# A change to a kernel

A Trainium2 kernel in raw Bass. Each change is traced through the code before it is run; then its result is given, and at the end why.

## The inputs

From the reference program:

~~~python
kernel_name = 'mk_decoder_postln_d2_seqx_r8_6ccbb5'
~~~

The reference program's inputs, by name, type and shape:

~~~text
x: float32 [4, 512, 128]
ctx_1024: float32 [4, 154, 128]
L0_attn_W_qkv: float32 [128, 384]
L0_attn_q_scale: float32 [128]
L0_attn_k_scale: float32 [128]
L0_attn_W_out: float32 [128, 128]
L0_xattn_Wq: float32 [128, 128]
L0_xattn_bq: float32 [128]
L0_xattn_Wk: float32 [128, 128]
L0_xattn_bk: float32 [128]
L0_xattn_Wv: float32 [128, 128]
L0_xattn_bv: float32 [128]
L0_xattn_Wo: float32 [128, 128]
L0_xattn_bo: float32 [128]
L0_ffn_gate_w: float32 [128, 8]
L0_ffn_gate_b: float32 [8]
L0_ffn_expert_w: float32 [8, 128, 128]
L0_ffn_expert_b: float32 [8, 128]
L1_attn_Wq: float32 [128, 128]
L1_attn_bq: float32 [128]
L1_attn_Wk: float32 [128, 128]
L1_attn_bk: float32 [128]
L1_attn_Wv: float32 [128, 128]
L1_attn_bv: float32 [128]
L1_attn_Wo: float32 [128, 128]
L1_attn_bo: float32 [128]
L1_xattn_Wq: float32 [128, 8, 128]
L1_xattn_Wkv: float32 [128, 8, 256]
L1_xattn_Wproj: float32 [8, 128, 128]
L1_xattn_b_proj: float32 [128]
L1_ffn_w_gate: int32 [384, 128]
L1_ffn_w_up: int32 [384, 128]
L1_ffn_w_down: int32 [128, 384]
~~~

## The kernel

This version passes the check below. Parts that the changes do not touch are left out, as marked.

~~~python
from contextlib import ExitStack
import numpy as np
import concourse.bass as bass
from concourse import mybir
F32 = mybir.dt.float32
BF16 = mybir.dt.bfloat16
I32 = mybir.dt.int32
ALU = mybir.AluOpType
ACT = mybir.ActivationFunctionType
AX = mybir.AxisListType
P = 128
B, S, D = 4, 512, 128
NB = S // P
H, HD = 16, 8
NQ = H // 4
C = 154
CR = C - P
CP = P + 32
XH = 8
E = 8
HID = 384
HC = HID // P
HEAD_SCALE = float(HD) ** -0.5
X_SCALE = float(D) ** -0.5
LN_EPS, QK_EPS = 1e-5, 1e-6
MASKED = -1e30
Q_PARTS = [0, 0, 0, 1, 1, 2]
K_PARTS = [0, 1, 2, 0, 1, 0]
SPLIT_ROWS = 96
MAX_ROW = 96
DVE_BLOCKS, ACT_BLOCKS = (0, 1), (2, 3)
TWO_ONES = float(np.array([0x3F803F80], np.uint32).view(np.float32)[0])
BANKS = {
    "S": (0, 1), "ST": (2, 3), "PV": (4,),
    "mT": (5,), "cT": (5,), "ctxT": (5,), "out": (4,), "x0T": (4,), "x1T": (4,),
    "xk": (2,), "xv": (3,), "xq": (1,), "qkv": (0, 1, 2, 3), "qkT": (0, 1),
    "wT": (6, 7), "wM": (6, 7),
    "x2T": (5,), "gate": (6,), "gT": (5,), "mb": (6,), "ex": (6, 7),
    "x3T": (5,), "lk": (6,), "lq": (7,), "lv": (5,), "kp": (6,), "A": (7,), "KV": (5,),
    "lo": (6, 7), "G": (6, 7), "Vm": (6, 7), "Vr": (6, 7),
    "x4T": (5,), "XS": (6, 7), "PT": (5,), "PR": (5,), "XO": (6, 7), "XOT": (6,),
    "x5T": (5,), "hid": (6, 7), "down": (6,),
}
WEIGHT = {}
SELF_PIECES = []
for pair in (0, 2):
    SELF_PIECES += [[(0, pair, 3)], [(0, pair + 1, 3)],
                    [(0, pair, 2), (384, pair, 0)], [(0, pair + 1, 2), (384, pair + 1, 0)],
                    [(0, pair, 1), (256, pair + 1, 1)]]
SELF_T_PIECES = ([[(0, h, 0)] for h in range(4)]
                 + [[(0, h, 1), (384, h, 3)] for h in range(4)]
                 + [[(0, h, 2), (256, h + 1, 2)] for h in (0, 2)])
PV_PARTS = ((0,), (1, 3), (2,))
# ... lines 54 to 73 stand in the diff
            if i == 3 and t >= 2:
# ... lines 75 to 81 stand in the diff
def finish_steps(b, a):
    yield b, "ctxT", a
    yield b, "out", a
    yield b, "moments", a
    yield b, "norm", a
def prep_steps(b):
    yield b, "x0T", 0
    for n in range(NB):
        yield b, "qkv", n
    yield b, "qk_moments"
# ... lines 92 to 98 stand in the diff
    yield finish[0]
    yield from prep[1:3]
    yield finish[1]
    yield from prep[3:5]
    yield finish[2]
    yield from prep[5:6]
    yield finish[3]
# ... lines 106 to 124 stand in the diff
    for n in range(SETUP_PRODUCTS):
        yield 0, "wM", n
def context_steps(b):
    for n in range(XH // 2):
        yield b, "G", n
    for n in range(2):
        yield b, "Vm", n
    yield b, "Vr"
def rest_steps(b):
    yield b, "x2T", 2
    yield b, "gate"
    yield b, "gate_logits"
    yield b, "ex", 0
    yield b, "gate_exps"
    yield b, "ex", 1
    yield b, "gates"
    for n in range(NB):
        yield b, "combine", n
        if n == 0:
            yield b, "gT"
        if n + 1 < NB:
            yield b, "ex", 2 * n + 2
            yield b, "ex", 2 * n + 3
    yield b, "mb"
    yield b, "moments", 2
    yield b, "norm", 2
    yield b, "x3T", 3
    yield b, "lk"
    yield b, "lq"
    yield b, "lv"
    yield b, "phi", 1
    yield b, "phi", 0
    yield b, "kp"
    yield b, "A"
    yield b, "KV"
    yield b, "lo", 0
    yield b, "lo", 1
# ... lines 162 to 168 left out
    for u in range(2 * NB + 2):
        if u < 2 * NB:
            yield b, "XS", 2 * u
        if 1 <= u <= 2 * NB:
            yield b, "sums", u - 1
        if u < 2 * NB:
            yield b, "XS", 2 * u + 1
        if u >= 2:
            yield b, "PT", u - 2
            yield b, "PR", u - 2
        if u == NB + 1:
            yield b, "XO", 0
    yield b, "XO", 1
    yield b, "XOT"
    yield b, "moments", 4
    yield b, "norm", 4
    yield b, "x5T", 5
    for c in range(HC):
        yield b, "hid", 2 * c
        yield b, "hid", 2 * c + 1
        yield b, "gated", c
    yield b, "down"
    yield b, "moments", 5
    yield b, "norm", 5
def places(steps):
    ends, at = [], 0.0
    for step in steps:
        at += WEIGHT.get(f"{step[1]} {step[2]}" if len(step) > 2 else step[1],
                         WEIGHT.get(step[1], 1.0))
        ends.append(at)
    return [end / at for end in ends]
def merged(a, b):
    a, b = list(a), list(b)
    row = [(at, 0, step) for at, step in zip(places(a), a)]
    row += [(at, 1, step) for at, step in zip(places(b), b)]
    row.sort(key=lambda entry: entry[:2])
# ... lines 205 to 211 stand in the diff
        elif b:
            yield from merged(attentions(b), rest_steps(b - 1))
        else:
            first = list(attentions(b))
            cut = first.index((0, "PV", 0, NQ - 1, 2))
            yield from merged(first[:cut], setup_steps())
            yield from first[cut:]
def plan(steps):
    place, count, turn = {}, [0] * 8, {}
    for step in steps:
        banks = BANKS.get(step[1])
        if banks is None:
            continue
        if step[1] == "PV":
            if step[4] != 2:
                continue
            step = step[:4]
        n = turn.get(step[1], 0)
        turn[step[1]] = n + 1
        bank = banks[n % len(banks)]
        place[step] = bank, count[bank]
        count[bank] += 1
    return place
def build(nc, x, ctx_1024, L0_attn_W_qkv, L0_attn_q_scale, L0_attn_k_scale, L0_attn_W_out,
          L0_xattn_Wq, L0_xattn_bq, L0_xattn_Wk, L0_xattn_bk, L0_xattn_Wv, L0_xattn_bv,
          L0_xattn_Wo, L0_xattn_bo, L0_ffn_gate_w, L0_ffn_gate_b, L0_ffn_expert_w,
          L0_ffn_expert_b, L1_attn_Wq, L1_attn_bq, L1_attn_Wk, L1_attn_bk, L1_attn_Wv,
          L1_attn_bv, L1_attn_Wo, L1_attn_bo, L1_xattn_Wq, L1_xattn_Wkv, L1_xattn_Wproj,
          L1_xattn_b_proj, L1_ffn_w_gate, L1_ffn_w_up, L1_ffn_w_down, out):
    steps = list(schedule())
    place = plan(steps)
    with ExitStack() as stack:
        def sb(name, shape, dt=F32):
            return stack.enter_context(nc.sbuf_tensor(name, shape, dt))
        def sem(name):
            return stack.enter_context(nc.semaphore(name))
        psum = stack.enter_context(nc.psum_tensor("psum", [P, 8, 512], F32))
        bank_filled = [sem(f"bank_filled{n}") for n in range(8)]
        bank_drained = [sem(f"bank_drained{n}") for n in range(8)]
        def bank(key):
            return psum[:, place[key][0], :]
        def filled(eng, key):
            k, n = place[key]
            eng.wait_ge(bank_filled[k], n + 1)
            return psum[:, k, :]
        def drained(eng, key):
            k, n = place[key]
# ... lines 259 to 267 stand in the diff
        wqkv = REST[:, 0:3 * D]
        xw_raw = within(REST, 3 * D, 2, D)
        ones, bvb = within(REST, 5 * D, 2, P)[:, 0, :], within(REST, 5 * D, 2, P)[:, 1, :]
        ident = sb("ident", [P, P])
        identb = sb("identb", [P, P], BF16)
        power = sb("power", [P, 8])
        zero = sb("zero", [P, 1])
        causal = sb("causal", [P, P])
        maskS = sb("maskS", [P, P], BF16)
        maskT = sb("maskT", [P, P], BF16)
        X0 = sb("X0", [P, 2, NB, D])
        X = {n: sb(name, [P, NB, D]) for n, name in ((1, "X1"), (2, "X2"), (3, "X35"), (4, "X4"))}
        X[5] = X[3]
        XB = [sb("XB_attn", [P, NB, D]), sb("XB_rest", [P, NB, D])]
        Y = [sb("Y_attn", [P, NB, D]), sb("Y_rest", [P, NB, D])]
        xT = {n: sb(name, [P, S]) for n, name in ((0, "xT01"), (2, "xT24"), (3, "xT35"))}
        xT |= {1: xT[0], 4: xT[2], 5: xT[3]}
        stats = [sb(f"stats{n}", [P, NB, 6]) for n in range(2)]
        moments = [sb(f"moments{n}", [P, NB, 2]) for n in range(2)]
        rstd = [sb(f"rstd{n}", [P, NB]) for n in range(2)]
        shift = [sb(f"shift{n}", [P, NB]) for n in range(2)]
        qkstats = sb("qkstats", [P, NB, 2, 6])
        qkmoments = sb("qkmoments", [P, NB, 2, 2])
        qkrstd = sb("qkrstd", [P, NB, 2])
        qkshift = sb("qkshift", [P, NB, 2])
        wqkv_p = sb("wqkv_p", [P, 3 * D])
        cols = sb("cols", [P, 16])
        COL = {n: i for i, n in enumerate(
            ("q_scale", "k_scale", "xbq", "xbk", "lbq", "lbk", "lbv", "bproj"))}
        QS, XBQ = 8, 9
        def col(i):
            i = COL.get(i, i)
            return cols[:, i:i + 1]
        wout = sb("wout", [P, D])
        Q6 = [sb(f"Q6_{n}", [P, H, S], BF16) for n in range(2)]
        K6 = [sb("K6_0", [P, H, S], BF16), sb("K6_1", [P, H, CP], BF16)]
        EX = sb("EX", [P, 10, 512])
# ... lines 305 to 327 left out
        VXR = sb("VXR", [P, NQ, P])
        nmax = sb("nmax", [P, 4, NB])
        nrest = sb("nrest", [P, 16])
        mparts = sb("mparts", [P, 2, 3, 16], BF16)
        mrows = sb("mrows", [48, 2, P], BF16)
# ... lines 333 to 336 left out
        cx = sb("cx", [P, B, D])
        cxr = sb("cxr", [CR, B, D])
        cT = sb("cT", [P, B, CP])
# ... lines 340 to 364 left out
        GP = sb("GP", [P, XH * C + 2 * 4 * CP])
        G = GP[:, 0:XH * C].rearrange("p (h c) -> p h c", h=XH)
        XP = GP[:, XH * C:].rearrange("p (n c) -> p n c", n=2)
        nxmax = sb("nxmax", [P, 2, 4])
        xsum = sb("xsum", [P, 2, 4])
        xrs = sb("xrs", [P, 2, 4])
        fT = sb("fT", [P, 3, HID])
        raw = Q6[1][:, :, :].rearrange("p h t -> p (h t)").bitcast(F32)
        rq = raw[:, 0:XH * D].rearrange("p (h e) -> p h e", h=XH)
        rkv = raw[:, XH * D:3 * XH * D].rearrange("p (h e) -> p h e", h=XH)
        wp = raw[:, 3 * XH * D:4 * XH * D].rearrange("p (h e) -> p h e", h=XH)
        whT = [within(GP, 0, XH, D), within(GP, XH * D, XH, D), VM]
        ff = [t[:, :, :].rearrange("p n d -> p (n d)")[:, 0:HID] for t in (X[3], X[4], XB[1])]
        def words(t):
            return t.rearrange("p h t -> p (h t)").bitcast(F32)
        x_loaded = [sem(f"x_loaded{b}") for b in range(B)]
        qkv_loaded = sem("qkv_loaded")
        early_loaded = sem("early_loaded")
        late_loaded = sem("late_loaded")
        zero_ready = sem("zero_ready")
        consts_ready = sem("consts_ready")
        zeros_ready = sem("zeros_ready")
        key_zeros_ready = sem("key_zeros_ready")
        late_zeros_ready = sem("late_zeros_ready")
        wqkv_ready = sem("wqkv_ready")
        x0_weights_ready = sem("x0_weights_ready")
        bias_cols_ready = sem("bias_cols_ready")
        ff_ready = sem("ff_ready")
        bvb_ready = sem("bvb_ready")
        eb_loaded = sem("eb_loaded")
        dve_step = sem("dve_step")
        pool_step = sem("pool_step")
        v_copied = sem("v_copied")
        qk_stats_ready = sem("qk_stats_ready")
        qk_rstd_ready = sem("qk_rstd_ready")
        qk_shift_ready = sem("qk_shift_ready")
# ... lines 401 to 407 stand in the diff
        rstd_ready = [sem(f"rstd_ready{n}") for n in range(6)]
        x_ready = [None] + [sem(f"x_ready{n}") for n in range(1, 7)]
        xb_ready = [sem("xb_ready0"), sem("xb_ready1")]
        gate_shifted = sem("gate_shifted")
        gate_exps = sem("gate_exps")
        gates_ready = sem("gates_ready")
        phi_clamped = sem("phi_clamped")
        phi_exps = sem("phi_exps")
        phi_ready = sem("phi_ready")
        vaug_ready = sem("vaug_ready")
        xmax_ready = sem("xmax_ready")
        xrs_ready = sem("xrs_ready")
        xp_ready = sem("xp_ready")
        pads_ready = sem("pads_ready")
        htanh_ready = sem("htanh_ready")
        q_cleared = sem("q_cleared")
        stored = sem("stored")
        N_EARLY, N_LATE = 16, 13
        QK_DMAS = len(Q_PARTS) + len(K_PARTS)
        def parts_sent(eng, b):
            if b == 1:
                eng.wait_ge(ff_ready, 1)
            elif b:
                eng.wait_ge(qk_placed[1], 16 * QK_DMAS * (b - 1))
        block = stack.enter_context(nc.Block())
        @block.sync
        def _(sp):
            def row(vec):
                return vec.rearrange("(o d) -> o d", o=1).partition_broadcast(P)
            def column(vec):
                return vec.rearrange("(d o) -> d o", o=1)
            def head_column(vec):
                return vec.rearrange("(h d) -> d h", d=HD)
            def load_x(b):
                sp.dma_start(X0[:, b % 2, :, :], x[b].rearrange("(n p) d -> p n d", p=P)
                             ).then_inc(x_loaded[b], 16)
# ... lines 444 to 473 left out
                 L1_ffn_w_up.rearrange("(c p) d -> p c d", p=P)),
                (fi[:, 2, :], L1_ffn_w_down),
            ]
            assert len(late) == N_LATE
            for dst, src in early:
                sp.dma_start(dst, src, allow_slow_non_contiguous=True).then_inc(early_loaded, 16)
            def load(those):
                for dst, src in those:
                    sp.dma_start(dst, src).then_inc(late_loaded, 16)
            load(late[:-3])
            def place_parts(a, b, w):
                if b == 0:
                    if w == 0:
                        sp.wait_ge(q_cleared if a else zeros_ready, 1)
                    else:
                        sp.wait_ge(late_zeros_ready if a else key_zeros_ready, 1)
                n = C if a and w else S
                if b:
                    filled(sp, (b - 1, "ST", a, NQ - 1, T_UNITS[a] - 1))
                to = (Q6, K6)[w][a]
                for part in range(3):
                    sp.wait_ge(part_ready[a][part], 2 * b + 1 + (w if a == 0 else 1 - w))
                    for s, slot_part in enumerate((Q_PARTS, K_PARTS)[w]):
                        if slot_part == part:
                            sp.dma_start(to[HD * s:HD * s + HD, :, 0:n],
                                         ((xkparts if w else xparts)[:, part, 0:n] if a else
                                          parts[:, w, part, 0:n])
                                         ).then_inc(qk_placed[a], 16)
            def qkT(b, w):
                place_parts(0, b, w)
                if b == 0 and w == 1:
                    drained(sp, (0, "qkT", 1))
                    load(late[-3:])
            def mT(b, a, g):
                drained(sp, (b, "mT", a, g))
                for p in range(3):
# ... lines 510 to 516 stand in the diff
                    load_x(b + 2)
            def norm(b, n):
                if n == 5:
                    sp.wait_ge(x_ready[6], NB * (b + 1))
                    sp.dma_start(out[b].rearrange("(n p) d -> p n d", p=P), XB[1][:, :, :]
                                 ).then_inc(stored, 16)
            def wT(b, n):
                if n == 0:
                    sp.wait_ge(late_zeros_ready, 1)
                    for m in range(NB):
                        sp.dma_start(eb[E * m:E * m + E, m, :], L0_ffn_expert_b
                                     ).then_inc(eb_loaded, 16)
            load_x(1)
            work = {"qkT": qkT, "xk": lambda b: place_parts(1, b, 1),
                    "xq": lambda b: place_parts(1, b, 0), "mT": mT, "moments": moments_,
                    "norm": norm, "wT": wT}
            for b, what, *at in steps:
                if what in work:
                    work[what](b, *at)
            sp.wait_ge(stored, 16 * B)
        @block.gpsimd
        def _(pool):
            done = [0]
            def step(ins):
                ins.then_inc(pool_step, 1)
                done[0] += 1
                pool.wait_ge(pool_step, done[0])
            nc.gpsimd.memset(zero[:, :], 0.0).then_inc(zero_ready, 1)
            nc.gpsimd.memset(power[:, :], -0.5)
            step(nc.gpsimd.memset(ones, 1.0))
            step(nc.gpsimd.affine_select(out=ident[:, :], in_=ones, pattern=[[-1, P]],
                                         compare_op=ALU.is_equal, fill=0.0, base=0,
                                         channel_multiplier=1))
            nc.gpsimd.tensor_copy(identb[:, :], ident[:, :])
            step(nc.gpsimd.affine_select(out=causal[:, :], in_=ones, pattern=[[1, P]],
                                         compare_op=ALU.is_ge, fill=0.0, base=0,
                                         channel_multiplier=-1))
# ... lines 554 to 620 left out
            for b, what, *at in steps:
                if what in work:
                    work[what](b, *at)
        @block.tensor
        def _(pe):
# ... lines 626 to 642 left out
            def to_features(key, src):
                transposes(key, [(P * n, src[:, n, :]) for n in range(NB)])
            def x_T(b, n):
                if n == 0:
                    pe.wait_ge(x_loaded[b], 16)
                    src = X0[:, b % 2, :, :]
                else:
                    pe.wait_ge(x_ready[n], NB * (b + 1))
                    src = X[n]
                to_features((b, f"x{n}T", n), src)
            def qkv(b, n):
                if n == 0:
                    drained(pe, (b, "x0T", 0))
                    if b == 0:
                        pe.wait_ge(wqkv_ready, 1)
                key = (b, "qkv", n)
                fills_(mm(fill(key)[:, 0:3 * D], xT[0][:, P * n:P * n + P], wqkv_p[:, :]), key)
            def qkT(b, w):
                if w == 0:
                    for n in range(NB):
                        drained(pe, (b, "qkv", n))
                to_features((b, "qkT", w), qkn[:, w, :, :])
            def scores(b, a, g, u):
                if g == u == 0:
                    if b == a == 0:
                        pe.wait_ge(zeros_ready, 1)
                    pe.wait_ge(qk_placed[a], 16 * QK_DMAS * (b + 1))
                key = (b, "S", a, g, u)
                to = fill(key)
                for at, h, q in PIECES[a][u]:
                    n = C if a else P * (q + 1)
                    last = mm(to[:, at:at + n], Q6[a][0:SPLIT_ROWS, 4 * g + h, P * q:P * q + P],
                              K6[a][0:SPLIT_ROWS, 4 * g + h, 0:n], start=True, stop=bool(a))
                    if not a:
                        last = mm(to[:, at + n - P:at + n], identb[:, :], maskS[:, :],
                                  start=False, stop=True)
# ... lines 679 to 685 stand in the diff
                    for h in range(4):
                        last = mm(to[32 * h:32 * h + 32, :], K6[1][:, 4 * g + h, P:CP],
                                  Q6[1][:, 4 * g + h, :], start=True, stop=True)
                elif a:
                    last = mm(to, K6[1][:, 4 * g + u, 0:P], Q6[1][:, 4 * g + u, :],
                              start=True, stop=True)
                else:
                    for at, h, k in SELF_T_PIECES[u]:
                        n = S - P * k
                        mm(to[:, at:at + n], K6[0][:, 4 * g + h, P * k:P * k + P],
                           Q6[0][:, 4 * g + h, P * k:S], start=True, stop=False)
                        last = mm(to[:, at:at + P], identb[:, :], maskT[:, :],
                                  start=False, stop=True)
                fills_(last, key)
            def values(b, a, g, part):
                key = (b, "PV", a, g)
                if part == 0 or a:
                    fill(key)
                to = bank(key)
                if a:
                    drained(pe, (b, "ST", 1, g, 4))
                    if g == 0:
                        drained(pe, (b, "xv"))
                    at = 5 * (g % 2)
                    for h in range(4):
                        mm(to[32 * h:32 * h + 32, :], VX[:, 4 * g + h, :], EX[:, at + h, :],
                           start=True, stop=False, skip_group_check=True)
                    fills_(mm(to, VXR[:, g, :], EX[:, at + 4, :], start=False, stop=True,
                              skip_group_check=True), key)
                    return
                drained(pe, (b, "ST", 0, g, (3, 7, 9)[part]))
                for k in PV_PARTS[part]:
                    for h in range(4):
                        n = S - P * k
                        u, at = [(u, at) for u, pieces in enumerate(SELF_T_PIECES)
                                 for at, hh, kk in pieces if (hh, kk) == (h, k)][0]
                        last = mm(to[32 * h:32 * h + 32, P * k:S], V[:, k, 4 * g + h, :],
                                  EX[:, u, at:at + n], start=part == 0, stop=part == 2)
                if part == 2:
                    fills_(last, key)
                else:
                    last.then_inc(ex_used, 1)
# ... lines 728 to 736 stand in the diff
                transposes((b, "cT", a, g), [(P * n, pvraw[:, P * n:P * n + P])
                                             for n in range(NB)])
            def ctx_T(b, a):
                drained(pe, (b, "cT", a, NQ - 1))
                to_features((b, "ctxT", a), ctx[:, :, :, :].rearrange("p n h d -> p n (h d)"))
            def out_product(b, a):
                drained(pe, (b, "ctxT", a))
                if b == a == 0:
                    pe.wait_ge(early_loaded, 16 * N_EARLY)
                key = (b, "out", a)
                to = fill(key)
                for n in range(NB):
                    last = mm(to[:, P * n:P * n + P], ctxT[:, P * n:P * n + P],
                              (xwo if a else wout)[:, :])
                fills_(last, key)
            def setup_T(b, n):
                key = (b, "wT", n)
                if n == 0:
                    pe.wait_ge(early_loaded, 16 * N_EARLY)
                    pe.wait_ge(late_zeros_ready, 1)
                if n < B:
                    transposes(key, [(0, cx[:, n, :]), (P, cxr[:, n, :])])
                    return
                if n == B:
                    pe.wait_ge(late_loaded, 16 * N_LATE)
                n -= B
                if n < 6:
                    h, src = 4 * (n // 3), (rq, rkv[:, :, 0:D], rkv[:, :, D:2 * D])[n % 3]
                    transposes(key, [(P * i, src[:, h + i, :]) for i in range(4)])
                elif n == 6:
                    transposes(key, [(P * i, lw[:, i, :]) for i in range(3)])
                else:
                    pe.wait_ge(ff_ready, 1)
                    transposes(key, [(P * c, ff[n - 7][:, P * c:P * c + P]) for c in range(HC)])
            def setup_products(b, n):
                if n == 0:
# ... lines 773 to 785 left out
            def cross_k(b):
                if b == 0:
                    pe.wait_ge(x0_weights_ready, 1)
                    for n in range(B):
                        drained(pe, (0, "wT", n))
                key = (b, "xk")
                fills_(mm(fill(key)[:, 0:C], xwk[:, :], cT[:, b, 0:C]), key)
            def cross_v(b):
                key = (b, "xv")
# ... lines 795 to 944 left out
            work = {"qkv": qkv, "qkT": qkT, "S": scores, "ST": scores_T, "PV": values,
                    "mT": max_T, "cT": products_T, "ctxT": ctx_T, "out": out_product,
                    "wT": setup_T, "wM": setup_products, "xk": cross_k, "xv": cross_v,
# ... lines 948 to 955 left out
            for b, what, *at in steps:
                if what in work:
                    work[what](b, *at)
        @block.scalar
        def _(act):
            copy = nc.scalar.copy
            def move(dst, key, n=512, rows_=P):
                src = filled(act, key)[0:rows_, 0:n]
                drains(copy(dst, src), key)
            def flat(t):
                return t.rearrange("p a b -> p (a b)")
            def qkv(b, n):
                src = filled(act, (b, "qkv", n))
                copy(V[:, n, :, 0:HD], src[:, 2 * D:3 * D].rearrange("p (h d) -> p h d", d=HD)
# ... lines 970 to 980 left out
            def cross_split(b, w):
                key = (b, ("xq", "xk")[w])
# ... lines 983 to 988 left out
                three, whole = (xkparts, xkf[:, :]) if w else (xparts, xqf)
                nc.scalar.activation(three[:, 0, :], src, ACT.Identity, bias=bias,
                                     scale=scale).then_inc(part_ready[1][0], 1)
                drains(nc.scalar.activation(whole, src, ACT.Identity, bias=bias,
                                            scale=scale), key)
            def qk_norm(b):
                act.wait_ge(qk_shift_ready, b + 1)
                parts_sent(act, b)
                for n in ACT_BLOCKS:
                    key = (b, "qkv", n)
                    for w in range(2):
                        last = nc.scalar.activation(
                            qkn[:, w, n, :], bank(key)[:, D * w:D * w + D], ACT.Identity,
                            bias=qkshift[:, n, w:w + 1], scale=qkrstd[:, n, w:w + 1])
                    drains(last, key)
            def norm(b, n):
                r = int(n >= 2)
                dst = XB[1] if n == 5 else X[n + 1]
                act.wait_ge(shift_ready[n], b + 1)
                for i in ACT_BLOCKS:
                    nc.scalar.activation(dst[:, i, :], Y[r][:, i, :], ACT.Identity,
                                         bias=shift[r][:, i:i + 1], scale=rstd[r][:, i:i + 1]
                                         ).then_inc(x_ready[n + 1], 1)
            def exponentials(b, a, g, u):
                key = (b, "ST", a, g, u)
                src = filled(act, key)
                if a == 0 and g == 0:
                    if u == 0 and b:
                        filled(act, (b - 1, "PV", 1, NQ - 1))
                elif a == 0 and u in (0, 4):
                    act.wait_ge(ex_used, 2 * (NQ * b + g - 1) + (1 if u == 0 else 2))
                elif a == 0 and u == 8:
                    filled(act, (b, "PV", 0, g - 1))
                elif a and u == 0 and g != 1:
                    filled(act, (b, "PV", 1, g - 2) if g else (b, "PV", 0, NQ - 1))
                slot = 5 * (g % 2) + u if a else u
                drains(nc.scalar.activation(EX[:, slot, :], src, ACT.Exp), key)
            def max_T(b, a, g):
# ... lines 1027 to 1035 stand in the diff
                    if n == 0:
                        act.wait_ge(late_zeros_ready, 1)
                    drains(copy(cT[:, n, 0:C], filled(act, key)[:, 0:C]), key)
                elif n < B + 6:
                    h, w = 4 * ((n - B) // 3), (n - B) % 3
                    move(flat(whT[w][:, h:h + 4, :]), key)
                elif n == B + 6:
                    move(flat(lwT[:, :, :]), key, 3 * D)
                else:
                    move(fT[:, n - B - 7, :], key, HID)
            def setup_products(b, n):
                key = (b, "wM", n)
                if n < 4:
                    drains(nc.scalar.activation(
                        flat((aT, mv)[n % 2][:, 4 * (n // 2):4 * (n // 2) + 4, :]),
                        filled(act, key), ACT.Copy, scale=1.0 if n % 2 else X_SCALE), key)
                else:
                    src = filled(act, key)
                    copy(lwv[:, :], src[:, 0:D])
                    drains(copy(rows[:, LBV, :], src[:, D:2 * D]), key)
            def gate_exps_(b):
                act.wait_ge(gate_shifted, b + 1)
                nc.scalar.activation(ge[:, :, :], gl[:, :, :], ACT.Exp).then_inc(gate_exps, 1)
            def phi_(b, w):
                act.wait_ge(phi_clamped, 2 * b + 2 - w)
                nc.scalar.activation(lexp[:, w, :], lexp[:, w, :], ACT.Exp).then_inc(phi_exps, 1)
            def cross_exps(b, i):
                u = i // 2
                act.wait_ge(xmax_ready, 4 * NB * b + i + 1)
                if i % 2 == 0 and u >= 2:
                    act.wait_ge(xp_ready, 2 * NB * b + u - 1)
                key = (b, "XS", i)
                src = filled(act, key)
                for j in range(2):
                    h = 2 * (i % 2) + j
                    last = nc.scalar.activation(
                        XE[:, u % 2, h, :], src[:, C * j:C * j + C], ACT.Exp,
                        bias=nxmax[:, u % 2, h:h + 1],
                        accum_out=xsum[:, u % 2, h:h + 1])
                drains(last, key)
            def cross_T(b, u):
# ... lines 1077 to 1081 left out
                drains(copy(XPT[:, 4 * g:4 * g + 4, at:at + P], src), key)
# ... lines 1083 to 1085 left out
            def cross_out(b, half):
                key = (b, "XO", half)
                src = filled(act, key)[:, 0:S // 2]
                drains(nc.scalar.activation(xoT[:, S // 2 * half:S // 2 * (half + 1)], src,
# ... lines 1090 to 1095 left out
            work = {"qkv": qkv, "qk_norm": qk_norm, "norm": norm, "qkT": qkT,
                    "xk": lambda b: cross_split(b, 1), "xq": lambda b: cross_split(b, 0), "ST": exponentials, "mT": max_T,
# ... lines 1098 to 1115 left out
            for b, what, *at in steps:
                if what in work:
                    work[what](b, *at)
        @block.vector
        def _(dve):
# ... lines 1121 to 1141 left out
            def qk_norm(b):
                dve.wait_ge(qk_rstd_ready, b + 1)
                parts_sent(dve, b)
                for n in DVE_BLOCKS:
# ... lines 1146 to 1151 left out
                    drains(last, key)
# ... lines 1153 to 1156 left out
            def split(rest, three, ready, n):
                vec.tensor_copy(three[:, 1, :], rest).then_inc(ready[1], 1)
                dve.wait_ge(ready[1], n)
                vec.tensor_tensor(three[:, 2, :], rest, three[:, 1, :], ALU.subtract
                                  ).then_inc(ready[2], 1)
                splits.append((ready[2], n))
            def qkT(b, w):
                key = (b, "qkT", w)
                dve.wait_ge(part_ready[0][0], 2 * b + w + 1)
                left_free()
                drains(vec.scalar_tensor_tensor(left[:, :], bank(key),
                                                col("k_scale") if w else col(QS),
                                                parts[:, w, 0, :], ALU.mult, ALU.subtract), key)
                drained(dve, key)
                split(left[:, :], parts[:, w, :, :], part_ready[0], 2 * b + w + 1)
            def cross_split(b, w):
                n = (S, C)[w]
                drained(dve, (b, ("xq", "xk")[w]))
                left_free()
                three, whole = (xkparts, xkf[:, :]) if w else (xparts, xqf)
                step(vec.tensor_tensor(left[:, 0:n], whole, three[:, 0, :], ALU.subtract))
                now()
                split(left[:, 0:n], three, part_ready[1], 2 * b + 2 - w)
            def maxima(b, a, g, u):
                key = (b, "S", a, g, u)
                src = filled(dve, key)
                pieces = PIECES[a][u]
                if len(pieces) == 2 and pieces[0][2] == pieces[1][2]:
                    (_, h, q), (w, _, _) = pieces
                    drains(vec.tensor_reduce(
                        nmax[:, h:h + 2, q:q + 1],
                        src[:, 0:2 * w].rearrange("p (h k) -> p h k", h=2),
                        AX.X, ALU.max, negate=True), key)
                else:
                    for at, h, q in pieces:
                        last = vec.tensor_reduce(nmax[:, h, q:q + 1], src[:, at:at + P * (q + 1)],
                                                 AX.X, ALU.max, negate=True)
                    drains(last, key)
                if u == len(PIECES[a]) - 1:
                    drained(dve, key)
                    if before(b, a, g):
# ... lines 1198 to 1204 stand in the diff
                    now()
                    step(vec.tensor_copy(three[:, 1, :], nrest[:, :]))
                    now()
                    vec.tensor_tensor(three[:, 2, :], nrest[:, :], three[:, 1, :],
                                      ALU.subtract).then_inc(mparts_ready, 1)
            def divided(b, a, g):
                key = (b, "cT", a, g)
                src = filled(dve, key).rearrange("p (n h d) -> p n h d", n=NB, h=4)
                step(vec.reciprocal(rsum[:, :, :], src[:, :, :, HD]))
                now()
                drains(vec.tensor_tensor(
                    ctx[:, :, 4 * g:4 * g + 4, :], src[:, :, :, 0:HD],
                    rsum[:, :, :].rearrange("p n (h o) -> p n h o", o=1).to_broadcast(
                        [P, NB, 4, HD]), ALU.mult), key)
            def moments_(b, n):
                r = int(n >= 2)
                y = Y[r]
                if n == 3:
                    linear_sum(b)
                else:
                    key = (b, "out", n) if n < 2 else (b, {2: "mb", 4: "XOT", 5: "down"}[n])
                    src = filled(dve, key)
                    if n == 1:
                        dve.wait_ge(xb_ready[0], b + 1)
                    if n == 2:
                        for i in range(NB):
                            drained(dve, (b, "ex", 2 * i + 1))
                    res = {0: X0[:, b % 2, :, :], 1: XB[0][:, :, :], 2: y[:, :, :]}.get(n)
                    if res is None:
                        res = X[n][:, :, :]
                    drains(vec.tensor_tensor(flat(y[:, :, :]), src, flat(res), ALU.add), key)
                    drained(dve, key)
                for i in range(NB):
                    last = vec.bn_stats(stats[r][:, i, :], y[:, i, :])
                step(last)
                now()
# ... lines 1241 to 1262 left out
            def cross_v(b):
                key = (b, "xv")
                src = filled(dve, key)
                for j in range(4):
                    at = slice(32 * j, 32 * j + CR)
                    vec.tensor_tensor(
                        VXR[at, :, 32 * j:32 * j + HD],
                        src[at, P:2 * P].rearrange("p (g h d) -> p g h d", g=NQ, h=4)[:, :, j, :],
                        rows[at, BV, :].rearrange("p (g h d) -> p g h d", g=NQ, h=4)[:, :, j, :],
                        ALU.add)
                drains(vec.tensor_tensor(VX[:, :, 0:HD],
# ... lines 1274 to 1278 left out
            def gate_logits(b):
# ... lines 1280 to 1282 left out
                drains(vec.tensor_tensor(gl[:, :, :], src, bias, ALU.add), key)
# ... lines 1284 to 1308 left out
            def combine(b, n):
# ... lines 1310 to 1312 left out
                for e in range(E):
# ... lines 1314 to 1323 left out
                    if e % 4 == 3:
                        drains(last, key)
                    else:
                        step(last)
            def clamp(b, w):
# ... lines 1329 to 1333 left out
                drains(vec.tensor_scalar(lpos[:, w, :], src, bias, 0.0, ALU.add, ALU.max), key)
# ... lines 1335 to 1339 left out
            def linear_v(b):
                key = (b, "lv")
                src = filled(dve, key).rearrange("p (n d) -> p n d", n=NB)
                drains(vec.tensor_tensor(vaug[:, :, 0:D], src,
                                         rows[:, LBV:LBV + 1, :].to_broadcast([P, NB, D]),
                                         ALU.add), key)
            def linear_mask(b):
                key = (b, "A")
                src = filled(dve, key).rearrange("p (n d) -> p n d", n=NB)
                drains(vec.tensor_tensor(
                    AT, src, causal[:, :].rearrange("p (o q) -> p o q", o=1).to_broadcast(
                        [P, NB, P]), ALU.mult), key)
            def linear_states(b):
# ... lines 1353 to 1358 left out
                drains(vec.tensor_tensor(state[:, 2, :], src[:, 2, :], state[:, 1, :], ALU.add),
                       key)
            def linear_sum(b):
                dve.wait_ge(xb_ready[1], b + 1)
                for i in range(2):
# ... lines 1364 to 1375 left out
                    drains(last, key)
# ... lines 1377 to 1385 left out
            def gated(b, c):
                gate, up = (b, "hid", 2 * c), (b, "hid", 2 * c + 1)
                dve.wait_ge(htanh_ready, HC * b + c + 1)
                drains(vec.scalar_tensor_tensor(hT[:, c, :], htanh[:, c, :], 1.0, bank(gate),
# ... lines 1390 to 1392 left out
                drains(vec.tensor_tensor(hT[:, c, :], src, hT[:, c, :], ALU.mult), up)
# ... lines 1394 to 1415 left out
            work = {"qk_moments": qk_moments, "qk_norm": qk_norm, "qkT": qkT,
                    "xk": lambda b: cross_split(b, 1), "xq": lambda b: cross_split(b, 0),
                    "xv": cross_v, "S": maxima, "cT": divided, "moments": moments_,
# ... lines 1419 to 1423 left out
            for b, what, *at in steps:
                if (b, what, *at) == (0, "xk"):
                    cross_weights()
                if what in work:
                    work[what](b, *at)
# ... lines 1429 to 1434 left out
def kernel(**inputs):
    import numpy as np
    import concourse.bacc as bacc
    from concourse.bass_utils import run_bass_kernel_spmd
# ... lines 1439 to 1445 left out
    out = nc.dram_tensor("out", (B, S, D), F32, kind="ExternalOutput").ap()
    build(nc, *args, out)
    return run_bass_kernel_spmd(nc, [arrays], core_ids=[0]).results[0]["out"]
~~~

## The check

Each version is built for the chip and then run in the instruction-level simulator with its race detector on. The run must end, and the outputs must be finite and agree with the reference within bounds. A version can fail by a data race, a semaphore race, a deadlock, NaN or inf, wrong values, a read of memory that it has not written, or a refusal by the build. The simulator fills memory that was never written with NaN and refuses most reads of bytes that still belong to an earlier tile. The race detector takes semaphore waits and drains, with what follows from them, as order. Queue order serves between TensorE's matmuls and transposes, except in the row-tile case below; on another engine it does not order a compute instruction's write after an earlier compute instruction's read, whatever the distance. It also counts as data races, when nothing orders them, two engines on one PSUM bank and 32-partition quadrant, reads included; two matmuls from different row tiles of one tiling mode into one bank and quadrant; and two Pool instructions in which different Q7 cores both read or both write the same 16 partitions, the cores being counted from each operand's start partition. A wait on an engine's compute instruction covers its earlier compute instructions. Most reads of SBUF or PSUM bytes last written under another tensor's name are refused, padding included.

## Change 1, to the kernel above

~~~diff
--- before.py
+++ after.py
@@ -54,20 +54,25 @@
 X_PIECES = [[(0, pair, q), (C, pair + 1, q)] for q in range(NB) for pair in (0, 2)]
 PIECES = SELF_PIECES, X_PIECES
 T_UNITS = len(SELF_T_PIECES), 5
+MADE = 2
 AHEAD = 4
 SETUP_TRANSPOSES = B + 3 * XH // 4 + 1 + 3
 SETUP_PRODUCTS = 2 * XH // 4 + 1
-def attention_steps(b, a, turns):
+def head_start(b, g):
+    for u in range(len(PIECES[0])):
+        yield b, "S", 0, g, u
+    yield b, "mT", 0, g
+def attention_steps(b, a, turns, made=0):
     units, t_units = len(PIECES[a]), T_UNITS[a]
     for t in turns:
         for i in range(AHEAD):
-            if t < NQ:
+            if made <= t < NQ:
                 yield b, "S", a, t, i
             if i == 1 and t >= 2:
                 yield b, "PV", a, t - 2, 2
                 yield b, "PV_out", a, t - 2
         for i in range(max(units - AHEAD, t_units)):
-            if t < NQ and AHEAD + i < units:
+            if made <= t < NQ and AHEAD + i < units:
                 yield b, "S", a, t, AHEAD + i
             if 1 <= t <= NQ and i < t_units:
                 yield b, "ST", a, t - 1, i
@@ -75,7 +80,7 @@
                 yield b, "cT", a, t - 2
             if a == 0 and i == 5 and 1 <= t <= NQ:
                 yield b, "PV", a, t - 1, 0
-            if i == t_units - 2 and t < NQ:
+            if i == t_units - 2 and made <= t < NQ:
                 yield b, "mT", a, t
         if a == 0 and 1 <= t <= NQ:
             yield b, "PV", a, t - 1, 1
@@ -92,7 +97,7 @@
     yield b, "qk_norm"
     for w in range(2):
         yield b, "qkT", w
-def between_steps(b):
+def between_steps(b, cross):
     finish, prep = list(finish_steps(b, 0)), list(prep_steps(b + 1)) if b + 1 < B else []
     yield from attention_steps(b, 0, [NQ + 1])
     yield from prep[:1]
@@ -106,19 +111,23 @@
     yield from prep[6:8]
     if b == 0:
         yield b, "clear_q"
+    yield from cross
     yield b, "x1T", 1
     yield from prep[8:]
     yield b, "xq"
+    if b + 1 < B:
+        yield from head_start(b + 1, 0)
     yield b, "placing"
 def attentions(b):
-    yield from attention_steps(b, 0, [1])
-    yield b, "xk"
-    yield b, "xv"
-    yield from attention_steps(b, 0, range(2, NQ + 1))
-    yield from between_steps(b)
+    yield from attention_steps(b, 0, [1], MADE)
+    cross = [(b, "xk"), (b, "xv")]
+    if b:
+        yield from cross
+    yield from attention_steps(b, 0, range(2, NQ + 1), MADE)
+    yield from between_steps(b, [] if b else cross)
     yield from attention_steps(b, 1, range(NQ))
     end = list(attention_steps(b, 1, range(NQ, NQ + 2))) + list(finish_steps(b, 1))
-    yield from merged(end, attention_steps(b + 1, 0, [0]) if b + 1 < B else [])
+    yield from merged(end, head_start(b + 1, 1) if b + 1 < B else [])
 def setup_steps():
     for n in range(SETUP_TRANSPOSES):
         yield 0, "wT", n
@@ -205,7 +214,8 @@
     yield from (step for _, _, step in row)
 def schedule():
     yield from prep_steps(0)
-    yield from attention_steps(0, 0, [0])
+    for g in range(MADE):
+        yield from head_start(0, g)
     for b in range(B + 1):
         if b == B:
             yield from rest_steps(b - 1)
@@ -259,9 +269,14 @@
             eng.wait_ge(bank_drained[k], n + 1)
         def drains(ins, key):
             return ins.then_inc(bank_drained[place[key][0]], 1)
+        groups = [(b, *at) for b, what, *at in steps if what == "mT"]
+        def side(b, a, g):
+            return groups.index((b, a, g)) % 2
         def before(b, a, g):
-            n = NQ * (2 * b + a) + g - 2
-            return (n // (2 * NQ), n // NQ % 2, n % NQ) if n >= 0 else None
+            n = groups.index((b, a, g))
+            return groups[n - 2] if n >= 2 else None
+        def wait_maxima(eng, b, a, g):
+            eng.wait_ge(max_placed[a][g % 2], 48 * (NQ // 2 * b + g // 2 + 1))
         REST = sb("REST", [P, 8 * S])
         def within(t, at, n, m):
             return t[:, at:at + n * m].rearrange("p (n m) -> p n m", n=n)
@@ -401,7 +416,7 @@
         part_ready = [[sem(f"part{n}_ready{a}") for n in range(3)] for a in range(2)]
         qk_placed = [sem("qk_placed0"), sem("qk_placed1")]
         mparts_ready = sem("mparts_ready")
-        max_placed = [sem("max_placed0"), sem("max_placed1")]
+        max_placed = [[sem(f"max_placed{a}_{n}") for n in range(2)] for a in range(2)]
         ex_used = sem("ex_used")
         stats_ready = [sem(f"stats_ready{n}") for n in range(6)]
         shift_ready = [sem(f"shift_ready{n}") for n in range(6)]
@@ -510,7 +525,7 @@
                     sp.dma_start(
                         Q6[a][MAX_ROW + p:MAX_ROW + p + 1, 4 * g:4 * g + 4, :].rearrange(
                             "o h (n q) -> o (h n) q", q=P),
-                        mrows[16 * p:16 * p + 16, g % 2, :]).then_inc(max_placed[a], 16)
+                        mrows[16 * p:16 * p + 16, side(b, a, g), :]).then_inc(max_placed[a][g % 2], 16)
             def moments_(b, n):
                 if n == 0 and b + 2 < B:
                     drained(sp, (b, "out", 0))
@@ -679,7 +694,7 @@
                 fills_(last, key)
             def scores_T(b, a, g, u):
                 if u == 0:
-                    pe.wait_ge(max_placed[a], 48 * (NQ * b + g + 1))
+                    wait_maxima(pe, b, a, g)
                 key = (b, "ST", a, g, u)
                 to = fill(key)
                 if a and u == 4:
@@ -728,9 +743,9 @@
             def max_T(b, a, g):
                 key = (b, "mT", a, g)
                 to = fill(key)
-                pe.wait_ge(mparts_ready, NQ * (2 * b + a) + g + 1)
+                pe.wait_ge(mparts_ready, groups.index((b, a, g)) + 1)
                 fills_(nc.tensor.transpose(to[0:48, 0:64].bitcast(BF16),
-                                           mparts[:, g % 2, :, :].rearrange("p a b -> p (a b)"),
+                                           mparts[:, side(b, a, g), :, :].rearrange("p a b -> p (a b)"),
                                            identb[:, :]), key)
             def products_T(b, a, g):
                 drained(pe, (b, "PV", a, g))
@@ -1027,9 +1042,8 @@
                 key = (b, "mT", a, g)
                 src = filled(act, key)
                 if before(b, a, g):
-                    b0, a0, g0 = before(b, a, g)
-                    act.wait_ge(max_placed[a0], 48 * (NQ * b0 + g0 + 1))
-                drains(copy(mrows[:, g % 2, :], src[0:48, 0:64].bitcast(BF16)), key)
+                    wait_maxima(act, *before(b, a, g))
+                drains(copy(mrows[:, side(b, a, g), :], src[0:48, 0:64].bitcast(BF16)), key)
             def setup_T(b, n):
                 key = (b, "wT", n)
                 if n < B:
@@ -1198,7 +1212,7 @@
                         b0, a0, g0 = before(b, a, g)
                         filled(dve, (b0, "mT", a0, g0))
                     m = nmax[:, :, :].rearrange("p h q -> p (h q)")
-                    three = mparts[:, g % 2, :, :]
+                    three = mparts[:, side(b, a, g), :, :]
                     step(vec.tensor_copy(three[:, 0, :], m))
                     now()
                     step(vec.tensor_tensor(nrest[:, :], m, three[:, 0, :], ALU.subtract))
~~~

### Trace

1. Hunks in order.
- `MADE = 2`, `head_start(b, g)` and `made` in `attention_steps`: they move the "S" and "mT" steps of self groups 0 and 1 (banks 0, 1 and 5).
- `between_steps(b, cross)`: takes "xk" and "xv" for batch 0 and puts `head_start(b + 1, 0)` after "xq".
- `attentions`: uses `MADE`; head 1 of the next batch is merged with the cross tail.
- `schedule`: two heads are made for batch 0.
- `groups`, `side`, `before`, `wait_maxima`: new numbering of groups and of the two halves of `mparts` and `mrows`.
- `max_placed`: two semaphores become four, [a][g % 2].
- SP `mT`, PE `scores_T`, PE `max_T`, ACT `max_T`, DVE `maxima`: use the new indices.

2. Is each S and mT made exactly once, and before its ST? Batch 0 gets heads 0 and 1 in `schedule`. Turn 1 runs with `made=2`, so `made <= t` is false: only ST(0), PV(0,0) and PV(0,1) come. Turns 2 and 3 make groups 2 and 3 with ST(1) and ST(2). Turn 4 has ST(3), and turn 5 in `between_steps` has PV(3,2). Batch b+1 gets head 0 in `between_steps(b)` and head 1 at the end of `attentions(b)`, both guarded by `b + 1 < B`. Batch 3 creates no head for batch 4. Cross calls keep `made=0`. Each group appears once.

3. Does `groups` match the order in which DVE finishes groups? The list for batch 0 is 0:(0,0,0), 1:(0,0,1), 2:(0,0,2), 3:(0,0,3), 4:(1,0,0), 5 to 8:(0,1,0..3), 9:(1,0,1), 10:(1,0,2), 11:(1,0,3), 12:(2,0,0), 13 to 16:(1,1,0..3), 17:(2,0,1). In a self turn the last S comes at i=5 and mT at i=8. In a cross turn the eighth S comes at i=3, just before mT at i=3. In a head all ten S precede mT. The merge partners (`end`, `rest_steps`, `setup_steps`) hold neither S nor mT, so groups never interleave and the single `nmax` serves one group at a time. PE waits `mparts_ready` for index + 1: 1 for (0,0,0), 5 for (1,0,0), 6 for (0,1,0). That count is what DVE has reached by then.

4. Can a half of `mparts` or `mrows` be rewritten too soon? Index 4 uses side 0, and index 5, cross group 0, uses side 1; the old `g % 2` would have put both on side 0. DVE waits on `filled(dve, (b0, "mT", a0, g0))` for index n-2, the last transpose that read that half. ACT runs `wait_maxima(act, *before(b, a, g))` before `copy(mrows[:, side(b, a, g), :]`, so the three DMAs of n-2 have landed. SP issues only after `drained(sp, (b, "mT", a, g))`. Every reader uses the same `side`, which closes the two buffers.

5. Are the DMA counts sound? The Trainium skill's DMA page warns that two DMAs in flight on one semaphore can fill each other's count. Each group sends three DMAs of 16, that is 48. For max_placed[0][0] the groups are indices 0, 2, 4, 10, 12; thresholds from `48 * (NQ // 2 * b + g // 2 + 1)` are 48 for (0,0,0), 96 for (0,0,2), 144 for (1,0,0), 192 for (1,0,2). For max_placed[0][1] they are 1, 3, 9, 11, 17, with 48, 96, 144 and so on. Cross: 5, 7, 13, 15 and 6, 8, 14, 16. Neighbours on one semaphore lie at least two indices apart. ACT at index n has waited for everything up to n-2, in its own order, and SP's DMA n follows ACT's drain. So an earlier set is complete before the next on that semaphore starts. Adjacent heads 0 and 1, which can both be in flight, sit on different semaphores.

6. Could a PE wait still be pending when a later group increments its semaphore? ST(0,0,0) waits at turn 1; mT(0,0,2) is in turn 2, later on PE, and SP cannot send before that transpose. ST(0,0,1) waits at the start of turn 2, mT(0,0,3) is in turn 3. ST(0,0,2) waits in turn 3, mT(1,0,0) comes after "xq". ST(0,0,3) waits in turn 4, and (1,0,1) is far later. No increment overtakes its wait.

7. Head (b+1,0,0) now runs before cross attention b. Are its operands in place, and are the old ones done with? `scores` at g == u == 0 waits `qk_placed[0]` for 192*(b+2)/... corrected: 16*12*(b'+1) with b' = b+1, so 384 for batch 1. SP reaches qkT(1,0), xk(0), qkT(1,1), xq(0), then mT(1,0,0), so both `place_parts(0, 1, w)` precede. `place_parts` waits `filled(sp, (b - 1, "ST", a, NQ - 1, ...))`, the last reader of `Q6[0]` and `K6[0]` for batch 0. SP's mT DMA into rows 96 to 98 stands after that in SP's program, so ST of the old batch is finished. S reads only `0:SPLIT_ROWS`, so the row DMAs of another head do not touch its bytes.

8. Can the early heads deadlock over PSUM? S alternates banks 0 and 1, and `plan` recounts from the new list. Head 0 follows xq (bank 1) and qkT (banks 0 and 1); those drains sit earlier on ACT and DVE. mT shares bank 5 with ctxT and cT; each is drained by a step at the same place in the list on its engine. Head 1 in the merged tail needs DVE maxima, ACT `max_T` and SP mT, whose waits point only to earlier indices. Two heads at the start need bank 5 drained by ACT between them, and ACT's mT(0,0,0) is earlier in its stream. No cycle is formed by the printed lines.

9. The order of ST and PV, which write and read EX, is unchanged. `ex_used` gives 2*(NQ*b+g-1)+1 or +2 as before. The list index `first.index((0, "PV", 0, NQ - 1, 2))` still exists, in the turn-5 part of `between_steps`, so all setup steps precede it.

10. xk(0) and xv(0) now follow "clear_q" and qkT(1,0). Does any counter depend on the old place? `part_ready[1]` for batch 0 needs xk first (1) then xq (2); xk still precedes xq. `left` is guarded by `left_free()` with the `splits` list filled in program order. xk uses bank 2 after qkv(1,2); ACT drains that in `qk_norm(1)`, earlier in its list. `qk_norm(1)` waits `ff_ready`, not xk. `place_parts(1, 0, 1)` waits `late_zeros_ready`, long met. PE `cross_k` waits on wT drains, earlier now than before.

11. DVE runs `cross_weights()` at (0,"xk"), so it now runs after all setup steps. If setup products waited on something it makes, PE would stop before "out" and DVE would never reach xk. The deciding lines (773 to 785 and the body of `cross_weights`) are left out. The only printed wait on `x0_weights_ready` is in `cross_k`. Whether `xw_raw` in `REST` keeps its bytes that long is also partly unseen; rest steps for batch 0 come after `attentions(0)` and hang on DVE's later norms.

12. Weighing: the new numbering, the four semaphores and the moved heads all close on printed waits. The riskiest access is the write of `mrows` and its DMA for (1,0,0) beside (0,1,0), closed by `wait_maxima(act, *before(b, a, g))`. What remains is a possible hang through unseen waits on `cross_weights`, without a printed line for it. The forecast is a pass.

Verdict before the run: it passes the check (chance of passing: 79 in 100).

### Result

The version passed the check.

## Why change 1 passed

A near version failed with a semaphore race:

~~~text
SemaphoreRace: SP (I-112) increments semaphore 149:max_placed0 from 48 to 64 and is not ordered after PE (I-923)'s wait for it >= 48, which can be met by SP (I-108) (incremented it to 16), SP (I-109) (incremented it to 32), SP (I-110) (incremented it to 48) and also by SP (I-109) (incremented it to 32), SP (I-110) (incremented it to 48) and this update: on hardware the wait may pass after either.
~~~

From that version to this one (the hunks that bear on the fault; 3 others are left out):

~~~diff
--- before.py
+++ after.py
@@ -274,4 +276,6 @@
             n = groups.index((b, a, g))
             return groups[n - 2] if n >= 2 else None
+        def wait_maxima(eng, b, a, g):
+            eng.wait_ge(max_placed[a][g % 2], 48 * (NQ // 2 * b + g // 2 + 1))
         REST = sb("REST", [P, 8 * S])
         def within(t, at, n, m):
@@ -413,5 +417,5 @@
         qk_placed = [sem("qk_placed0"), sem("qk_placed1")]
         mparts_ready = sem("mparts_ready")
-        max_placed = [sem("max_placed0"), sem("max_placed1")]
+        max_placed = [[sem(f"max_placed{a}_{n}") for n in range(2)] for a in range(2)]
         ex_used = sem("ex_used")
         stats_ready = [sem(f"stats_ready{n}") for n in range(6)]
@@ -522,5 +526,5 @@
                         Q6[a][MAX_ROW + p:MAX_ROW + p + 1, 4 * g:4 * g + 4, :].rearrange(
                             "o h (n q) -> o (h n) q", q=P),
-                        mrows[16 * p:16 * p + 16, side(b, a, g), :]).then_inc(max_placed[a], 16)
+                        mrows[16 * p:16 * p + 16, side(b, a, g), :]).then_inc(max_placed[a][g % 2], 16)
             def moments_(b, n):
                 if n == 0 and b + 2 < B:
@@ -691,5 +695,5 @@
             def scores_T(b, a, g, u):
                 if u == 0:
-                    pe.wait_ge(max_placed[a], 48 * (NQ * b + g + 1))
+                    wait_maxima(pe, b, a, g)
                 key = (b, "ST", a, g, u)
                 to = fill(key)
@@ -1039,6 +1043,5 @@
                 src = filled(act, key)
                 if before(b, a, g):
-                    b0, a0, g0 = before(b, a, g)
-                    act.wait_ge(max_placed[a0], 48 * (NQ * b0 + g0 + 1))
+                    wait_maxima(act, *before(b, a, g))
                 drains(copy(mrows[:, side(b, a, g), :], src[0:48, 0:64].bitcast(BF16)), key)
             def setup_T(b, n):
~~~

Making two head starts up front lets the row-maximum DMAs of (0,0,0) and (0,0,1) be in flight together, before PE reaches its wait for (0,0,0). That is where it could most easily have broken. What keeps it right is `max_placed[a][g % 2]` in `mT`, with the same index in `wait_maxima`.

In the near version both groups counted on `max_placed0`. PE I-923 waits for 48, meant for I-108, I-109 and I-110. I-112 raises the count from 48 to 64, likely as the first DMA of (0,0,1). Nothing orders it after that wait or after I-108, so I-109, I-110 and I-112 could reach 48 without I-108. The rule is in the message, and the Trainium skill's DMA page gives the same: one semaphore per in-flight slot.

Now (0,0,1) counts elsewhere, and the next user of `max_placed0_0` is (0,0,2). Its DMAs follow `drained(sp, (b, "mT", a, g))`. Before that drain, ACT has waited for 48 through `wait_maxima(act, *before(b, a, g))`. PE's transpose for it stands in turn 2, after the turn 1 wait of ST(0,0,0). Users of one semaphore stay at least two places apart in `groups` (0, 2, 4, 10, 12 and 1, 3, 9, 11, 17; cross 5, 7, 13, 15 and 6, 8, 14, 16), so ACT's wait separates each pair.

On a chip. No chip run of this version is shown, and a pass in the simulator leaves that open.

The trace in hindsight. Step 5 decided it, with step 6 for the PE waits of the self groups. Step 6 does not walk the cross groups, which hold likewise: ST(0,1,0) waits in turn 1 and mT(0,1,2) comes in turn 2.

Step 12 is false where it calls (1,0,0) beside (0,1,0) "closed by `wait_maxima(act, *before(b, a, g))`". These are indices 4 and 5; `before` of index 5 is index 3, (0,0,3). What parts them is `side`, halves 0 and 1, as step 4 itself says. Step 12 also ranks this above the shared count, which was the risk the near version's run showed.

Step 11 rested on left-out lines about `cross_weights` and `REST`. The pass settles that doubt for the simulator: no hang, no data race and no wrong values.

To carry over. When a schedule change lets two groups of DMAs be in flight before a wait for the first group's count alone, check that they do not count on one semaphore, and that each semaphore's next user is ordered, for every wait on the previous count, after that wait or after the increments it counted.
